# A change to a kernel

A Trainium2 kernel in raw Bass. Each change is traced through the code before it is run; then its result is given, and at the end why.

## The inputs

From the reference program:

~~~python
kernel_name = 'mk_perceiver_d2_seqx_r2_59c0d2'
~~~

The reference program's inputs, by name, type and shape:

~~~text
x: float32 [8, 128, 512]
ctx_1024: float32 [8, 2048, 512]
L0_xattn_key_down: float32 [8, 512, 64]
L0_xattn_query_down: float32 [8, 512, 64]
L0_xattn_query_down_bias: float32 [8, 1, 64]
L0_xattn_value_down: float32 [8, 512, 128]
L0_xattn_value_up: float32 [8, 128, 512]
L0_attn_Wq: float32 [512, 1024]
L0_attn_Wk: float32 [512, 1024]
L0_attn_Wv: float32 [512, 512]
L0_attn_Wo: float32 [512, 512]
L0_attn_lambda_q1: float32 [32]
L0_attn_lambda_k1: float32 [32]
L0_attn_lambda_q2: float32 [32]
L0_attn_lambda_k2: float32 [32]
L0_attn_gamma: float32 [512]
L0_attn_beta: float32 [512]
L0_ffn_Wq: float32 [512, 512]
L0_ffn_Wk: float32 [512, 512]
L0_ffn_Wv: float32 [512, 512]
L0_ffn_Wo: float32 [512, 512]
L0_ffn_g1: float32 [512]
L0_ffn_b1: float32 [512]
L0_ffn_g2: float32 [512]
L0_ffn_b2: float32 [512]
L0_ffn_Wg: float32 [512, 8]
L0_ffn_W1: float32 [8, 512, 256]
L0_ffn_W2: float32 [8, 256, 512]
L1_xattn_Wq: float32 [512, 512]
L1_xattn_bq: float32 [512]
L1_xattn_Wk: float32 [512, 512]
L1_xattn_bk: float32 [512]
L1_xattn_Wv: float32 [512, 512]
L1_xattn_bv: float32 [512]
L1_xattn_Wo: float32 [512, 512]
L1_xattn_bo: float32 [512]
L1_attn_Wq: float32 [512, 512]
L1_attn_Wk: float32 [512, 512]
L1_attn_Wv: float32 [512, 512]
L1_attn_Wo: float32 [512, 512]
L1_attn_bo: float32 [512]
L1_attn_proj: float32 [16, 128, 32]
L1_ffn_Win: float32 [512, 64]
L1_ffn_bin_: float32 [64]
L1_ffn_W1: float32 [64, 16]
L1_ffn_b1: float32 [64, 16]
L1_ffn_W2: float32 [64, 16]
L1_ffn_b2: float32 [64]
L1_ffn_Wout: float32 [64, 512]
L1_ffn_bout: float32 [512]
~~~

## The kernel

This version passes the check below. Parts that the changes do not touch are left out, as marked.

~~~python
import math
from contextlib import ExitStack
import concourse.bass as bass
from concourse import mybir
F32 = mybir.dt.float32
I32 = mybir.dt.int32
U32 = mybir.dt.uint32
ALU = mybir.AluOpType
ACT = mybir.ActivationFunctionType
AX = mybir.AxisListType
P = 128
B = 8
D = 512
DC = D // P
NK = 2048
CH = 512
NCH = NK // CH
# ... lines 18 to 26 left out
    def bank(self, key):
        return self.banks[self.at[key] % len(self.banks)]
    def count(self, turn, key):
        return turn * self.n + self.at[key] + 1
# ... lines 31 to 38 left out
        for key in order:
            done[by(key)] = self.number[key] = done.get(by(key), 0) + 1
    def bank(self, key):
        return self.banks[self.at[key] % len(self.banks)]
    def count(self, key):
        return self.number[key]
# ... lines 45 to 51 left out
class Chain:
    def __init__(self, engine, sem, per_turn=0, turn=0):
        self.engine, self.sem, self.per_turn, self.base, self.n = engine, sem, per_turn, turn * per_turn, 0
# ... lines 55 to 58 left out
    def hold(self):
        self.engine.sem_inc(self.sem, 1)
# ... lines 61 to 66 left out
    def sb(self, name, shape, dtype=F32):
        return self.ctx.enter_context(self.nc.sbuf_tensor(f"{self.phase}_{name}", shape, dtype))
    def ps(self, name, shape, dtype=F32):
        return self.ctx.enter_context(self.nc.psum_tensor(f"{self.phase}_{name}", shape, dtype))
    def sem(self, name):
        return self.ctx.enter_context(self.nc.semaphore(f"{self.phase}_{name}"))
# ... lines 73 to 94 left out
class RowStats:
    def __init__(self, s, name):
        self.stats, self.mv = s.sb(name + "_stats", [P, B, 6]), s.sb(name + "_mv", [P, B, 2])
        self.var, self.half = s.sb(name + "_var", [P, B]), s.sb(name + "_half", [P, B])
# ... lines 99 to 106 left out
    def finish(self, nc, link, batches):
        cols = slice(batches[0], batches[-1] + 1)
        var, half, tmp, y = self.var[:, cols], self.half[:, cols], self.tmp[:, cols], self.rstd[:, cols]
# ... lines 110 to 122 left out
def load(engine, dst, src, sem):
    engine.dma_start(dst, src.rearrange("(c p) n -> p c n", p=P)).then_inc(sem, 16)
# ... lines 125 to 136 left out
def wait_tiles(engine, turn, rings, fill, *reads):
    need = {}
    for key in (fill, *reads):
        ring = next(r for r in rings if key in r.at)
        count = ring.at[key] + 1 + (len(ring.banks) if key is not fill else 0)
        need[ring.out] = (ring.n, max(count, need.get(ring.out, (0, 0))[1]))
    for sem, (per_turn, count) in need.items():
        engine.wait_ge(sem, turn * per_turn + count)
def swishmax_context(nc, x_dram, x_sb, ident, ident_dram, ready, ctx_dram, ctx_t_dram, a, ahead, early):
    H, A, C = 8, 64, 128
# ... lines 147 to 175 stand in the diff
        neg_max, total, factor, scale = (s.sb(n, [P, 2, HG, NCH]) for n in ("neg_max", "total", "factor", "scale"))
        row_min, row_sum = s.sb("row_min", [P, HG]), s.sb("row_sum", [P, HG])
        bank = [s.ps(f"bank{n}", [P, CH]) for n in range(2)]
# ... lines 179 to 190 stand in the diff
        maxed = s.sem("maxed")
        exped = s.sem("exped")
        weighted = s.sem("weighted")
        summed = s.sem("summed")
        spread_out = s.sem("spread_out")
# ... lines 196 to 202 stand in the diff
            return attended[i // 2][:, i % 2]
        def side(which, c, k, m):
            if which in (S1, S2, S4):
# ... lines 206 to 301 stand in the diff
                    a22 = context[:, c, 2:4, 2 * P:]
                    s1, s2, s4 = (sides[:, c, n] for n in range(3))
# ... lines 304 to 327 stand in the diff
                    what, u = t[0], t[1]
                    e = u % 2
                    if what == "exp":
                        c, r = t[2], t[3]
                        n = u * NCH + c
                        act.wait_ge(maxed, n * HG + r + 1)
                        nc.scalar.activation(xes[:, n % XES, r, :], score[r][:], ACT.Exp, bias=neg_max[:, e, r, c:c + 1]).then_inc(exped, 1)
                    elif what == "abs":
# ... lines 336 to 344 stand in the diff
                    elif what == "values":
# ... lines 346 to 356 stand in the diff
                        nc.scalar.copy(weights_t[:, n % 2, B11:B21 + 1], ring.bank(t)[:].rearrange("p (j k q) -> p j k q", k=2, q=P)).then_inc(out_a, 1)
            @block.vector
            def _(dve):
                link = Chain(dve, chain)
                for t in dve_steps:
                    what, u = t[0], t[1]
                    e = u % 2
                    if what == "max":
                        c, r = t[2], t[3]
                        dve.wait_ge(scored, (u * NCH + c) * HG + r + 1)
                        nc.vector.tensor_reduce(neg_max[:, e, r, c:c + 1], score[r][:], AX.X, ALU.max, negate=True).then_inc(maxed, 1)
                    elif what == "weigh":
# ... lines 369 to 371 left out
                        nc.vector.tensor_tensor(xe, xe, score[r][:], ALU.mult).then_inc(weighted, 1)
                    elif what == "combine":
                        dve.wait_ge(maxed, (u + 1) * NCH * HG)
                        link(nc.vector.tensor_reduce(row_min[:], neg_max[:, e], AX.X, ALU.min))
                        nc.vector.tensor_tensor(scale[:, e], row_min[:].unsqueeze(2).broadcast_to([P, HG, NCH]), neg_max[:, e],
                                                ALU.subtract).then_inc(spread_out, 1)
                        dve.wait_ge(summed, (u + 1) * NCH * HG)
# ... lines 379 to 384 left out
                    elif what == "scale":
                        c = t[2]
                        slot = (u * NCH + c) % XES
                        for r in range(HG):
                            nc.vector.tensor_scalar(xes[:, slot, r, :], xes[:, slot, r, :], scale[:, e, r, c:c + 1], None,
                                                    ALU.mult).then_inc(scaled, 1)
# ... lines 391 to 404 stand in the diff
                        else:
                            dve.wait_ge(x_loaded, 16 * (B - 1))
                        rows_of_x.take(nc, link, range(u, B if u else 1), x_sb)
                    elif what == "norm":
                        rows_of_x.apply(nc, hidden[:], u, x_sb).then_inc(normed_x, 1)
                    else:
                        dve.wait_ge(full_d, ring.count(t))
                        if what == "turned":
                            n = u * NCH + t[2]
                            w = weights_t[:, n % 2]
                            b12, b22 = (ring.bank(t)[:, 2 * h * P:2 * (h + 1) * P].rearrange("p (k q) -> p k q", q=P) for h in range(2))
                            link(nc.vector.tensor_copy(w[:, B22], b22))
                            dve.wait_ge(out_a, ring.count(("turned", u, t[2], 0)))
                            nc.vector.tensor_tensor(w[:, T1], b12, w[:, B11], ALU.subtract)
                            link(nc.vector.tensor_tensor(w[:, T3], w[:, B22], b12, ALU.subtract))
                            dve.sem_inc(out_d, 1)
                            link(nc.vector.tensor_tensor(w[:, T2], w[:, B22], w[:, T1], ALU.subtract))
# ... lines 422 to 428 stand in the diff
                            dve.wait_ge(w_loaded["query"], 16 * 2)
                            last = nc.vector.tensor_tensor(queries_t[:, e], ring.bank(t)[:].rearrange("p (m q) -> p m q", q=P),
                                                           q_bias[:].unsqueeze(2).broadcast_to([P, NG, P]), ALU.add)
                        elif what == "output":
                            b = u // NG
                            if u % NG:
                                dve.wait_ge(out_d, ring.count(("output", u - 1)))
                            last = nc.vector.tensor_tensor(x_sb[:, b, :], x_sb[:, b, :], ring.bank(t)[:], ALU.add)
                        last.then_inc(out_d, 1)
            @block.tensor
            def _(pe):
                def evicted(key):
                    pe.wait_ge(ring.out_of(key), ring.count(key))
                for t in pe_steps:
                    what, u = t[0], t[1]
                    b, g = divmod(u, NG)
# ... lines 445 to 458 stand in the diff
                        c = t[2]
                        n = u * NCH + c
                        evicted(("turned", u, c, 0))
                        pe.wait_ge(combined, n + 1)
                        pe.wait_ge(sided, b * NCH + c + 1)
                        if c == 0 and u:
                            pe.wait_ge(values_out_a, u)
                            pe.wait_ge(values_out_d, u)
# ... lines 467 to 472 left out
                        last.then_inc(attended_chunk, 1)
                        continue
                    before = ring.before(t)
# ... lines 476 to 500 stand in the diff
                        pe.wait_ge(ready, 16)
                        for c in range(DC):
                            last = nc.tensor.transpose(bank_t[:, c * P:(c + 1) * P], hidden[:, c * P:(c + 1) * P], ident[:])
                    elif what == "query":
                        evicted(("hidden", u))
                        pe.wait_ge(w_loaded["query"], 16 * 2)
                        for m in range(NG):
                            for c in range(DC):
                                last = nc.tensor.matmul(bank_t[:, m * P:(m + 1) * P], w_query[:, c, m * P:(m + 1) * P], hidden_t[:, c, :],
                                                        start=c == 0, stop=c == DC - 1)
# ... lines 511 to 517 stand in the diff
class Ahead:
    def __init__(self, s, ctx_t_dram, w_dram, dram):
        self.stream = s.sb("stream", [P, NCH, DC, CH])
        self.w = s.sb("w", [P, DC, D])
        self.ctx_t_dram, self.w_dram, self.dram = ctx_t_dram, w_dram, dram
        self.w_loaded = s.sem("w_loaded")
# ... lines 524 to 529 left out
    def load(self, engine, j):
        b, c = AHEAD[j]
        engine.dma_start(self.stream[:, j % 2], self.ctx_t_dram[b * NCH + c]
                         .rearrange("(t p) k -> p t k", p=P)).then_inc(self.landed[j % 2], 16)
    def store(self, engine, j):
        engine.dma_start(self.dram[j], self.staged[:, j % 2].rearrange("p g k d -> p (g k d)")).then_inc(self.stored[j % 2], 16)
def token_attention(nc, phase, x_sb, source, ident, a, twin, finish, ahead, chunks, early):
    H, HD = 16, 32
    STREAMS = 2 if twin else 1
    DQ = STREAMS * D
    QT = DQ // P
    SR = P // HD
    SETS = QT // SR
    NG = H // SR
    SCALE = 1.0 / math.sqrt(HD)
    LAMBDA_INIT = 0.8 - 0.6 * math.exp(-0.3 * (12 - 1))
    with ExitStack() as ctx:
# ... lines 547 to 549 left out
        hidden = s.sb("hidden", [P, 2, D])
        hidden_t = s.sb("hidden_t", [P, 2, DC, P])
        queries_t = s.sb("queries_t", [P, 2, QT, P])
        keys_t = s.sb("keys_t", [P, 2, QT, P])
# ... lines 554 to 563 left out
        total = s.sb("total", [P, 2, SR, SR])
# ... lines 565 to 571 left out
        score = [s.ps(f"score{r}", [P, CH]) for r in range(SR)]
        loaded = s.sem("loaded")
        w_loaded, w_loads = s.sem("w_loaded"), 16 * (3 if twin else 4)
        normed_x = s.sem("normed_x")
        full_a, out_a = s.sem("full_a"), s.sem("out_a")
        full_d, out_d = s.sem("full_d"), s.sem("out_d")
# ... lines 578 to 595 left out
        spare = [("ahead", j, k) for j in chunks for k in range(DC)]
# ... lines 597 to 640 left out
        pe_steps = [x for t in range(B + 2) for x in pe_slot(t)]
        act_steps = [x for t in range(B + 2) for x in act_slot(t)]
        dve_steps = [("norm", 0)] + [x for t in range(B + 2) for x in dve_slot(t)]
        pool_steps = [("norm", 0)] * (not twin) + [x for t in range(B + 2) for x in pool_slot(t)]
        BY_SCALAR = {("query", 0), ("query", 1), ("value", 0), ("turned", 0), ("turned", 2)} | {("ahead", k) for k in range(DC)}
        tiles = [t for t in pe_steps if t[0] != "score"]
# ... lines 647 to 649 left out
        with nc.Block() as block:
            @block.sync
            def _(sp):
# ... lines 653 to 662 left out
                for j in chunks:
                    if j + 2 < len(AHEAD):
                        sp.wait_ge(full_a, ring_a.count(0, ("ahead", j, DC - 1)))
                        ahead.load(sp, j + 2)
                    sp.wait_ge(out_a, ring_a.landed(0, ("ahead", j, DC - 1)))
                    ahead.store(sp, j)
            @block.scalar
            def _(act):
                act.sem_inc(out_a, 2)
# ... lines 672 to 674 left out
                for t in act_steps:
# ... lines 676 to 689 left out
                    act.wait_ge(full_a, ring_a.count(0, t))
# ... lines 691 to 701 left out
                    last.then_inc(out_a, 1)
            @block.vector
            def _(dve):
                dve.sem_inc(out_d, 2)
# ... lines 706 to 724 left out
                for t in dve_steps:
# ... lines 726 to 757 left out
                    dve.wait_ge(full_d, ring_d.count(0, t))
# ... lines 759 to 800 left out
            def _(pe):
                def evicted(key):
                    r = ring_a if key in ring_a.at else ring_d
                    pe.wait_ge(r.out, r.landed(0, key))
                for t in pe_steps:
                    what, b, n = t
                    if what == "score":
# ... lines 808 to 812 left out
                        for i in range(SR):
                            for r in range(SR):
                                rows = slice(r * HD, (r + 1) * HD)
# ... lines 816 to 866 left out
def experts(nc, x_sb, mid, ident, a, ahead, chunks, later):
    E, F = 8, 256
    TURNS = 2
    NB = B // TURNS
    FT = E * F // P
    FE = F // P
    with ExitStack() as ctx:
# ... lines 874 to 881 left out
        inner_t = s.sb("inner_t", [P, FT, NB * P])
# ... lines 883 to 902 left out
        full_a, out_a = s.sem("full_a"), s.sem("out_a")
        full_d, out_d = s.sem("full_d"), s.sem("out_d")
# ... lines 905 to 911 left out
        spare = [("ahead", j, k) for j in chunks for k in range(DC)]
# ... lines 913 to 1051 left out
                            wait_tiles(pe, i, (ring_a, ring_d), t, ("inner", e * FE), ("inner", e * FE + 1))
# ... lines 1053 to 1057 left out
def softmax_context(nc, x_sb, ident, a, ahead, own, later):
    H, HD = 16, 32
    HG = P // HD
    NG = H // HG
    NU = B * NG
    SCALE = 1.0 / math.sqrt(HD)
    KEYS, VALUES, EXPS = 8, 10, 6
    with ExitStack() as ctx:
# ... lines 1066 to 1070 left out
        context_t = ahead.stream
        keys_t = s.sb("keys_t", [P, KEYS, CH])
# ... lines 1073 to 1075 left out
        queries_t = s.sb("queries_t", [P, 2, NG, P])
        heads_t = s.sb("heads_t", [P, 2, NG, P])
        hidden = s.sb("hidden", [P, D])
        hidden_t = s.sb("hidden_t", [P, DC, P])
        rows_of_x = RowStats(s, "x")
        neg_max, total, factor, scale = (s.sb(n, [P, 2, HG, NCH]) for n in ("neg_max", "total", "factor", "scale"))
        row_min, row_sum = s.sb("row_min", [P, HG]), s.sb("row_sum", [P, HG])
        bank = [s.ps(f"bank{n}", [P, CH]) for n in range(3)]
        attended = s.ps("attended", [P, P])
        score = [s.ps(f"score{r}", [P, CH]) for r in range(HG)]
        loaded = s.sem("loaded")
        w_loaded = {"k": own.loaded["k"], "q": own.loaded["q"], "v": ahead.w_loaded, "o": s.sem("loaded_o")}
        normed_x = s.sem("normed_x")
        ctx_t_landed = own.ctx_t_landed
        full_a, out_a = s.sem("full_a"), s.sem("out_a")
        full_d, out_d = s.sem("full_d"), s.sem("out_d")
# ... lines 1092 to 1097 left out
        attended_chunk, heads_out = s.sem("attended_chunk"), s.sem("heads_out")
# ... lines 1099 to 1101 left out
        LAG = NCH + 1
# ... lines 1103 to 1115 left out
        def act_step(n):
            u, c = divmod(n, NCH)
            out = [("exp", u, c, r) for r in range(HG)] * (u < NU)
            out += [("turned", u - 1, c, r) for r in range(HG) if turned_by_scalar(u - 1, c, r)] * (1 <= u <= NU)
            return out + [("value", u + 1, c)] * (u + 1 < NU and (u + 1, c) not in load_no) + [("factor", u)] * (c == NCH - 1 and u < NU)
        def dve_step(n):
            u, c = divmod(n, NCH)
            b, g = divmod(u, NG)
            out = [("max", u, c, r) for r in range(HG)] * (u < NU) + [("key", u + 1, c)] * (u + 1 < NU)
            out += [("turned", u - 1, c, r) for r in range(HG) if not turned_by_scalar(u - 1, c, r)] * (1 <= u <= NU)
            if c < NCH - 1:
                out += [("scale", u - 1, c + 1)] * (1 <= u <= NU)
            else:
                out += [("combine", u), ("scale", u, 0)] * (u < NU)
            out += [("heads", (n - LAG) // NCH)] * (n - LAG >= 0 and (n - LAG) % NCH == NCH - 1)
            out += [("norm", b + 1)] * (g == 1 and c == 0 and b + 1 < B)
            out += [("later", b - 1)] * (g == 1 and c == 2 and b >= 1)
            out += [("hidden", b + 1)] * (g == 2 and c == 1 and b + 1 < B) + [("query", b + 1)] * (g == 2 and c == 2 and b + 1 < B)
            return out + [("output", b - 1)] * (g == 1 and c == 1 and b >= 1)
        STEPS = NU * NCH + LAG
        first_tiles = [(what, 0, c) for c in range(NCH) for what in ("key", "value") if what == "key" or (0, c) not in load_no]
        pe_steps = first_tiles + [("hidden", 0), ("query", 0)] + [t for n in range(STEPS) for t in pe_step(n)] + [("output", B - 1)]
        act_steps = first_tiles + [t for n in range(STEPS) for t in act_step(n)]
        dve_steps = [("norm", 0), ("hidden", 0), ("query", 0)]
        dve_steps += [t for n in range(STEPS) for t in dve_step(n)] + [("output", B - 1)]
        ring = SharedRing(bank, [t for t in pe_steps if t[0] not in ("score", "attend")],
                          {"a": full_a, "d": full_d}, {"a": out_a, "d": out_d},
                          lambda t: "a" if t[0] == "value" or t in first_tiles or t[0] == "turned" and turned_by_scalar(*t[1:]) else "d")
# ... lines 1144 to 1265 left out
                def evicted(key):
                    pe.wait_ge(ring.out_of(key), ring.count(key))
# ... lines 1268 to 1345 left out
def kernel_attention(nc, x_sb, ident, a, own, later):
    H, HD, M = 16, 32, 128
    HG = P // HD
    NG = H // HG
# ... lines 1350 to 1358 left out
        hidden = s.sb("hidden", [P, 2, D])
# ... lines 1360 to 1372 left out
        bank = [s.ps(f"bank{n}", [P, CH]) for n in range(4)]
        score = [s.ps(f"score{r}", [P, CH]) for r in range(HG)]
        bias_loaded, grouped = s.sem("bias_loaded"), s.sem("grouped")
        w_loaded = own.loaded
        ones_set = s.sem("ones_set")
        normed_x = s.sem("normed_x")
        full_a, out_a = s.sem("full_a"), s.sem("out_a")
        full_d, out_d = s.sem("full_d"), s.sem("out_d")
# ... lines 1381 to 1414 left out
        pe_steps = [x for t in range(B + 2) for x in pe_slot(t)]
        act_steps = [x for t in range(B + 2) for x in act_slot(t)]
        dve_steps = [("norm", 0)] + [x for t in range(B + 2) for x in dve_slot(t)]
        BY_SCALAR = {("value", 0), ("features_t", 0), ("features_t", 2), ("hidden", 0), ("num", 0), ("sums", 1)}
        ring = SharedRing(bank, [t for t in pe_steps if t[0] != "score"], {"a": full_a, "d": full_d}, {"a": out_a, "d": out_d},
                          lambda t: "a" if (t[0], t[2]) in BY_SCALAR else "d")
# ... lines 1421 to 1544 left out
                def evicted(key):
                    pe.wait_ge(ring.out_of(key), ring.count(key))
# ... lines 1547 to 1623 left out
class NetWeights:
    M, INNER = 64, 16
# ... lines 1626 to 1635 left out
        self.rows = RowStats(s, "x")
# ... lines 1637 to 1639 left out
    def load(self, sp):
        a, M = self.a, self.M
        sp.wait_ge(self.zeroed, 1)
        for half in range(2):
            rows = slice(half * M, (half + 1) * M)
            units_of = slice(half * self.UNITS, (half + 1) * self.UNITS)
            sp.dma_start(self.w_in[:, :, rows], a["Win"].rearrange("(c p) m -> p c m", p=P)).then_inc(self.loaded, 16)
            sp.dma_start(self.bias_in[rows, :], a["bin"].unsqueeze(1)).then_inc(self.loaded, 16)
            for dst, name in ((self.w1, "W1"), (self.b1, "b1"), (self.w2, "W2")):
                sp.dma_start(dst[rows, :], a[name][:, units_of]).then_inc(self.loaded, 16)
            sp.dma_start(self.w_out[rows, :], a["Wout"]).then_inc(self.loaded, 16)
        sp.dma_start(self.b2[0:M, :], a["b2"].unsqueeze(1)).then_inc(self.loaded, 16)
        sp.dma_start(self.bias_out[:], broadcast(a["bout"])).then_inc(self.loaded, 16)
def scalar_nets(nc, x_sb, out_dram, ident, own):
    TURNS = 2
    NB = B // TURNS
# ... lines 1656 to 1658 left out
        hidden = s.sb("hidden", [P, B, D])
# ... lines 1660 to 1668 left out
        full_a, out_a = s.sem("full_a"), s.sem("out_a")
        full_d, out_d = s.sem("full_d"), s.sem("out_d")
        set_up, relued, summed, stored = s.sem("set_up"), s.sem("relued"), s.sem("summed"), s.sem("stored")
# ... lines 1672 to 1769 left out
        self.stream, self.ctx_t_dram = ahead.stream, ctx_t_dram
        self.dram = {n: a["w" + n] for n in "kq"}
        self.loaded = {n: s.sem("context_loaded_" + n) for n in "kq"}
        self.ctx_t_landed = [s.sem(f"ctx_t_landed{c}") for c in range(NCH)]
    def load_context_t(self, engine, b, c):
        engine.dma_start(self.stream[:, c], self.ctx_t_dram[b * NCH + c]
                         .rearrange("(t p) k -> p t k", p=P)).then_inc(self.ctx_t_landed[c], 16)
# ... lines 1777 to 1782 left out
        self.rows = RowStats(s, "features")
    def load(self, sp, name):
        load(sp, self.w[name], self.a["w" + name], self.loaded[name])
# ... lines 1786 to 1795 left out
        ahead = Ahead(Space(nc, ctx, "ahead"), t["context_t"], t["L1_xattn_Wv"], ahead_dram)
# ... lines 1797 to 1827 left out
    context = a.pop("ctx_1024")
# ... lines 1829 to 1854 left out
~~~

## The check

Each version is built for the chip and then run in the instruction-level simulator with its race detector on. The run must end, and the outputs must be finite and agree with the reference within bounds. A version can fail by a data race, a semaphore race, a deadlock, NaN or inf, wrong values, a read of memory that it has not written, or a refusal by the build. The simulator fills memory that was never written with NaN and refuses most reads of bytes that still belong to an earlier tile. The race detector takes semaphore waits and drains, with what follows from them, as order. Queue order serves between TensorE's matmuls and transposes, except in the row-tile case below; on another engine it does not order a compute instruction's write after an earlier compute instruction's read, whatever the distance. It also counts as data races, when nothing orders them, two engines on one PSUM bank and 32-partition quadrant, reads included; two matmuls from different row tiles of one tiling mode into one bank and quadrant; and two Pool instructions in which different Q7 cores both read or both write the same 16 partitions, the cores being counted from each operand's start partition. A wait on an engine's compute instruction covers its earlier compute instructions. Most reads of SBUF or PSUM bytes last written under another tensor's name are refused, padding included.

## Change 1, to the kernel above

~~~diff
--- before.py
+++ after.py
@@ -147,29 +147,36 @@
     HG = P // A
     NG = H // HG
     NU = B * NG
-    KEYS, XES = 6, 5
+    NQ = NU // 2
+    ODD_KEYS, XES = 5, 5
     A11, A12, A22, S1, S2, S3, S4 = range(7)
     B11, B21, B22, T1, T3, T2, T4 = range(7)
     PRODUCTS = ((A11, B11), (A12, B21), (S4, B22), (S1, T1), (S3, T3), (S2, T2), (A22, T4))
+    P1, P2, P3, P5, P7, P6, P4 = range(7)
+    KEY_TILES = ((P1, P6), (P7, P5), (P2, P3), (P4,))
     with ExitStack() as ctx:
         s = Space(nc, ctx, "swishmax")
         w_key = ahead.w
         w_query = s.sb("w_query", [P, DC, H * A])
         q_bias = s.sb("q_bias", [P, DC])
-        down = s.sb("down", [P, 2, HG, DC, C])
-        up = s.sb("up", [P, 2, HG, D])
+        down = s.sb("down", [P, HG, DC, C])
+        up = s.sb("up", [P, HG, D])
         context = s.sb("context", [P, NCH, DC, D])
         sides = s.sb("sides", [P, NCH, 3, 2, D // 2])
-        context_t = ahead.stream
-        keys_t = s.sb("keys_t", [P, KEYS, CH])
+        context_t = [ahead.stream[:, 2 * n] for n in range(2)]
+        spare = [ahead.stream[:, 2 * n + 1].rearrange("p c k -> p (c k)") for n in range(2)]
+        context_sides = [t[:, 0:3 * D].rearrange("p (s k n) -> p s k n", k=2, n=2 * P) for t in spare]
+        first_sum, u2, u3, u4 = (t[:, 3 * D + 2 * P * n:3 * D + 2 * P * (n + 1)] for t in spare for n in range(2))
+        key_sides = s.sb("key_sides", [P, NG // 2, 3, 2, P])
+        keys_t = s.sb("keys_t", [P, NCH + ODD_KEYS, CH])
         xes = s.sb("xes", [P, XES, HG, CH])
-        unused = s.sb("unused", [P, HG, CH])
+        unused = s.sb("unused", [P, CH])
         weights_t = s.sb("weights_t", [P, 2, 7, 2, P])
         queries_t = s.sb("queries_t", [P, 2, NG, P])
         values_t = s.sb("values_t", [P, DC, HG, P])
-        pair = s.sb("pair", [P, 2, 2, P])
+        first_product = s.sb("first_product", [P, 2, P])
         partial = s.sb("partial", [P, 3, 2, P])
-        inner_t = s.sb("inner_t", [P, 2, HG, P])
+        inner_t = s.sb("inner_t", [P, HG, P])
         hidden = s.sb("hidden", [P, D])
         hidden_t = s.sb("hidden_t", [P, DC, P])
         rows_of_x = RowStats(s, "x")
@@ -179,12 +186,13 @@
         attended = [s.ps(f"attended{n}", [P, 2, 2, P]) for n in range(4)]
         score = [s.ps(f"score{r}", [P, CH]) for r in range(HG)]
         w_loaded = {name: s.sem("loaded_" + name) for name in ("first_key", "key", "query")}
-        slab_landed = [s.sem(f"slab_landed{n}") for n in range(2)]
+        slab_landed = s.sem("slab_landed")
         sided, combined = s.sem("sided"), s.sem("combined")
+        key_sided, ctx_t_sided, first_copied = s.sem("key_sided"), s.sem("ctx_t_sided"), s.sem("first_copied")
         first_x_loaded, x_loaded = s.sem("first_x_loaded"), s.sem("x_loaded")
         normed_x = s.sem("normed_x")
         ctx_landed = [s.sem(f"ctx_landed{c}") for c in range(NCH)]
-        ctx_t_landed = [s.sem(f"ctx_t_landed{c}") for c in range(NCH)]
+        ctx_t_landed = [s.sem(f"ctx_t_landed{n}") for n in range(2)]
         full_a, out_a = s.sem("full_a"), s.sem("out_a")
         full_d, out_d = s.sem("full_d"), s.sem("out_d")
         scored = s.sem("scored")
@@ -196,7 +204,7 @@
         factored = s.sem("factored")
         scaled = s.sem("scaled")
         attended_chunk = s.sem("attended_chunk")
-        values_out_a, values_out_d, values_out_p = s.sem("values_out_a"), s.sem("values_out_d"), s.sem("values_out_p")
+        values_out_a, values_out_d = s.sem("values_out_a"), s.sem("values_out_d")
         chain, chain_pool = s.sem("chain"), s.sem("chain_pool")
         LAG = NCH + 1
         def product(i):
@@ -206,96 +214,139 @@
                 return sides[:, c, (S1, S2, S4).index(which), k, m * P:(m + 1) * P]
             lower, right = which in (A12, A22), which in (A22, S3)
             return context[:, c, 2 * lower + k, 2 * right * P + m * P:2 * right * P + (m + 1) * P]
+        def key_side(which, p, k):
+            if which in (S1, S2, S4):
+                return key_sides[:, p, (S1, S2, S4).index(which), k, :]
+            lower, right = which in (A12, A22), which in (A22, S3)
+            g = 2 * p + (0 if right else 1)
+            return w_key[:, 2 * lower + k, g * P:(g + 1) * P]
+        def context_side(which, n, k):
+            if which in (T1, T2, T4):
+                return context_sides[n][:, (T1, T2, T4).index(which), k, :]
+            lower, right = which in (B21, B22), which in (B22, T3)
+            return context_t[n][:, 2 * lower + k, 2 * right * P:2 * (right + 1) * P]
+        def keys_of(u, c):
+            q = u // 2
+            return keys_t[:, NCH + (q * NCH + c) % ODD_KEYS if u % 2 else c, :]
+        def prod(q, c):
+            return [("prod", q, c, i) for i in range(4)]
+        def key_tiles(n):
+            if n < 1 or (n - 1) // (2 * NCH) + 1 >= NQ:
+                return [], []
+            q, (c, half) = (n - 1) // (2 * NCH) + 1, divmod((n - 1) % (2 * NCH), 2)
+            tiles = prod(q, c)[2 * half:2 * half + 2]
+            return tiles[:1], tiles[1:]
+        def first_keys(n):
+            return {0: (prod(0, 1), prod(0, 2)), 1: (prod(0, 3), [])}.get(n, ([], []))
         def pe_step(n):
             u, c = divmod(n, NCH)
             b, g = divmod(u, NG)
-            out = [("key", 0, c + 1)] * (u == 0 and c + 1 < NCH) + [("score", u, c)] * (u < NU)
-            key, turned = [("key", u + 1, c)] * (u + 1 < NU), [("turned", u - 1, c, r) for r in range(HG)] * (1 <= u <= NU)
+            early_keys, late_keys = first_keys(n)
+            key, key_late = key_tiles(n)
+            turned = [("turned", u - 1, c, r) for r in range(HG)] * (1 <= u <= NU)
+            out = early_keys + [("score", u, c)] * (u < NU) + late_keys
             out += key + turned if n <= LAG else turned[:1] + key + turned[1:]
-            out += [("attend", (n - LAG) // NCH, (n - LAG) % NCH)] * (0 <= n - LAG < NU * NCH)
+            out += [("attend", (n - LAG) // NCH, (n - LAG) % NCH)] * (0 <= n - LAG < NU * NCH) + key_late
             out += [("inner", (n - LAG) // NCH - 1)] * (n - LAG >= NCH and (n - LAG) % NCH == 0)
             out += [("output", (n - LAG) // NCH - 1)] * (n - LAG >= NCH and (n - LAG) % NCH == 1)
             return out + [("hidden", b + 1)] * (g == 2 and c == 1 and b + 1 < B) + [("query", b + 1)] * (g == 2 and c == 2 and b + 1 < B)
+        def firsts(tiles):
+            return [t for t in tiles if t[3] == 0]
         def act_step(n):
             u, c = divmod(n, NCH)
-            out = [("key", 0, c + 1)] * (u == 0 and c + 1 < NCH)
-            key, turned = [("key", u + 1, c)] * (u + 1 < NU), [("turned", u - 1, c, 0)] * (1 <= u <= NU)
+            early_keys, late_keys = first_keys(n)
+            key, key_late = key_tiles(n)
+            turned = [("turned", u - 1, c, 0)] * (1 <= u <= NU)
+            out = firsts(early_keys)
             if n <= LAG:
-                out += [("exp", u, c, r) for r in range(HG)] * (u < NU) + key + turned
+                out += [("exp", u, c, r) for r in range(HG)] * (u < NU) + firsts(late_keys + key) + turned
             else:
-                out += [("exp", u, c, 0)] * (u < NU) + turned + [("exp", u, c, 1)] * (u < NU) + key
+                out += [("exp", u, c, 0)] * (u < NU) + turned + [("exp", u, c, 1)] * (u < NU) + firsts(key)
             out += [("abs", u, c, r) for r in range(HG)] * (u < NU)
             out += [("factor", u)] * (c == NCH - 1 and u < NU)
             return out + [("values", (n - LAG) // NCH, 0)] * (n - LAG >= 0 and (n - LAG) % NCH == NCH - 1)
         def dve_step(n):
             u, c = divmod(n, NCH)
             b, g = divmod(u, NG)
-            out = [("max", u, c, r) for r in range(HG)] * (u < NU) + [("weigh", u, c, r) for r in range(HG)] * (u < NU)
-            out += [("turned", u - 1, c, 1)] * (1 <= u <= NU)
+            early_keys, late_keys = first_keys(n)
+            key, key_late = key_tiles(n)
+            out = early_keys + [("max", u, c, r) for r in range(HG)] * (u < NU) + [("weigh", u, c, r) for r in range(HG)] * (u < NU)
+            out += late_keys + key + [("turned", u - 1, c, 1)] * (1 <= u <= NU)
             if c < NCH - 1:
                 out += [("scale", u - 1, c + 1)] * (1 <= u <= NU)
             else:
                 out += [("combine", u), ("scale", u, 0)] * (u < NU)
-            out += [("inner", (n - LAG) // NCH - 1)] * (n - LAG >= NCH and (n - LAG) % NCH == 0)
+            out += key_late + [("inner", (n - LAG) // NCH - 1)] * (n - LAG >= NCH and (n - LAG) % NCH == 0)
             out += [("output", (n - LAG) // NCH - 1)] * (n - LAG >= NCH and (n - LAG) % NCH == 1)
             out += [("values", (n - LAG) // NCH, 1)] * (n - LAG >= 0 and (n - LAG) % NCH == NCH - 1)
             out += [("stats", 1)] * (n == 1) + [("norm", b + 1)] * (g == 1 and c == 2 and b + 1 < B)
             return out + [("hidden", b + 1)] * (g == 2 and c == 1 and b + 1 < B) + [("query", b + 1)] * (g == 2 and c == 2 and b + 1 < B)
         STEPS = NU * NCH + LAG + 1
-        pe_steps = [("key", 0, 0), ("hidden", 0), ("query", 0)]
+        pe_steps = prod(0, 0) + [("hidden", 0), ("query", 0)]
         pe_steps += [t for n in range(STEPS) for t in pe_step(n)] + [("output", NU - 1)]
-        act_steps = [("key", 0, 0)] + [t for n in range(STEPS) for t in act_step(n)]
-        dve_steps = [("stats", 0), ("norm", 0), ("hidden", 0), ("query", 0)] + [t for n in range(STEPS) for t in dve_step(n)] + [("output", NU - 1)]
+        act_steps = firsts(prod(0, 0)) + [t for n in range(STEPS) for t in act_step(n)]
+        dve_steps = [("key_sides", 0), ("stats", 0), ("norm", 0)] + prod(0, 0) + [("hidden", 0), ("query", 0), ("key_sides", 1)] + [t for n in range(STEPS) for t in dve_step(n)] + [("output", NU - 1)]
         ring = SharedRing(bank, [t for t in pe_steps if t[0] not in ("score", "attend")],
                           {"a": full_a, "d": full_d}, {"a": out_a, "d": out_d},
-                          lambda t: "a" if t[0] == "key" or t[0] == "turned" and t[3] == 0 else "d")
+                          lambda t: "a" if t[0] == "turned" and t[3] == 0 else "d")
         with nc.Block() as block:
             @block.sync
             def _(sp):
-                def load_context_t(b, c):
-                    sp.dma_start(context_t[:, c], ctx_t_dram[b * NCH + c].rearrange("(t p) k -> p t k", p=P)).then_inc(ctx_t_landed[c], 16)
-                load(sp, w_key[:, :, 0:P], a["key_down"][:, 0:P], w_loaded["first_key"])
+                def load_context_t(q, c):
+                    n = q * NCH + c
+                    if n >= 2:
+                        last = ("prod", (n - 2) // NCH, (n - 2) % NCH, 3)
+                        sp.wait_ge(full_d, ring.count(last))
+                    sp.dma_start(context_t[n % 2], ctx_t_dram[q // 2 * NCH + c].rearrange("(t p) k -> p t k", p=P)).then_inc(ctx_t_landed[n % 2], 16)
+                def load_context(b, c):
+                    if b:
+                        sp.wait_ge(attended_chunk, (b * NG - 1) * NCH + c + 1)
+                    sp.dma_start(context[:, c], ctx_dram[b * NCH + c].rearrange("(k p) d -> p k d", p=P)).then_inc(ctx_landed[c], 16)
+                def load_slab(u):
+                    g = u % NG
+                    if u:
+                        sp.wait_ge(full_d, ring.count(("output", u - 1)))
+                    for r in range(HG):
+                        sp.dma_start(down[:, r], a["value_down"][HG * g + r].rearrange("(t p) c -> p t c", p=P)).then_inc(slab_landed, 16)
+                    sp.dma_start(up[:], a["value_up"][HG * g:HG * g + HG].rearrange("h c d -> c h d")).then_inc(slab_landed, 16)
+                load(sp, w_key[:, :, 0:2 * P], a["key_down"][:, 0:2 * P], w_loaded["first_key"])
                 load_context_t(0, 0)
                 sp.dma_start(x_sb[:, 0, :], x_dram[0]).then_inc(first_x_loaded, 16)
                 sp.dma_start(ident[:], ident_dram).then_inc(ready, 16)
+                load_context_t(0, 1)
                 load(sp, w_query[:], a["query_down"], w_loaded["query"])
                 sp.dma_start(q_bias[:], a["query_bias"]).then_inc(w_loaded["query"], 16)
-                load_context_t(0, 1)
-                load(sp, w_key[:, :, P:], a["key_down"][:, P:], w_loaded["key"])
+                load(sp, w_key[:, :, 2 * P:], a["key_down"][:, 2 * P:], w_loaded["key"])
+                load_context_t(0, 2)
                 for b in range(1, B):
                     sp.dma_start(x_sb[:, b, :], x_dram[b]).then_inc(x_loaded, 16)
-                for c in range(2, NCH):
-                    load_context_t(0, c)
-                def load_slab(u):
-                    g = u % NG
-                    for r in range(HG):
-                        sp.dma_start(down[:, u % 2, r], a["value_down"][HG * g + r].rearrange("(t p) c -> p t c", p=P)).then_inc(slab_landed[u % 2], 16)
-                    sp.dma_start(up[:, u % 2], a["value_up"][HG * g:HG * g + HG].rearrange("h c d -> c h d")).then_inc(slab_landed[u % 2], 16)
-                for n in range(NU * NCH):
-                    u, c = divmod(n, NCH)
-                    b, g = divmod(u, NG)
-                    if g == NG - 2 and b + 1 < B:
-                        sp.wait_ge(full_a, ring.count(("key", u + 1, c)))
-                        load_context_t(b + 1, c)
-                    if c == NCH - 1:
-                        if u >= 2:
-                            sp.wait_ge(full_d, ring.count(("output", u - 2)))
+                load_context(0, 0)
+                load_context_t(0, 3)
+                load_context(0, 1)
+                load_context_t(1, 0)
+                load_context(0, 2)
+                load_context_t(1, 1)
+                load_context(0, 3)
+                load_slab(0)
+                for n in range(STEPS):
+                    m = n // 2 + 1 + NCH
+                    if n % 2 == 0 and m >= NCH + 2 and m < NQ * NCH:
+                        load_context_t(m // NCH, m % NCH)
+                    b, c = divmod(n - 1, NG * NCH)
+                    if n > 1 and 1 <= b < B and c < NCH:
+                        load_context(b, c)
+                    u, c = divmod(n - 6, NCH)
+                    if u >= 1 and c == 0 and u < NU:
                         load_slab(u)
-                    if u == NU - 2 and c < 2:
-                        sp.wait_ge(full_a, ring.count(("key", NU - 1, c)))
-                        ahead.load(sp, c)
-                sp.wait_ge(full_a, ring.count(("key", NU - 1, NCH - 1)))
+                last = ("prod", NQ - 1, NCH - 1, 3)
+                sp.wait_ge(out_d, ring.count(last))
+                for c in range(2):
+                    ahead.load(sp, c)
                 load(sp, ahead.w[:], ahead.w_dram, ahead.w_loaded)
                 load(sp, early.tile, early.dram, early.loaded)
             @block.gpsimd
             def _(pool):
                 link = Chain(pool, chain_pool)
-                def fetch(b, c):
-                    if b:
-                        pool.wait_ge(attended_chunk, (b * NG - 1) * NCH + c + 1)
-                    else:
-                        pool.wait_ge(ctx_t_landed[NCH - 2], 16)
-                    pool.dma_start(context[:, c], ctx_dram[b * NCH + c].rearrange("(k p) d -> p k d", p=P)).then_inc(ctx_landed[c], 16)
                 def combine_sides(b, c):
                     pool.wait_ge(ctx_landed[c], 16 * (b + 1))
                     a11, a12, a21 = context[:, c, 0:2, 0:2 * P], context[:, c, 2:4, 0:2 * P], context[:, c, 0:2, 2 * P:]
@@ -304,24 +355,32 @@
                     link(nc.gpsimd.tensor_tensor(s1, a21, a22, ALU.add))
                     link(nc.gpsimd.tensor_tensor(s2, s1, a11, ALU.subtract))
                     link(nc.gpsimd.tensor_tensor(s4, a12, s2, ALU.subtract))
-                    nc.gpsimd.tensor_tensor(a21, a11, a21, ALU.subtract).then_inc(sided, 1)
-                def first_value(u):
-                    pool.wait_ge(values_out_a, u + 1)
-                    nc.gpsimd.tensor_tensor(values_t[:, 0:2, 0, :], pair[:, 0], pair[:, 1], ALU.add).then_inc(values_out_p, 1)
-                for b in range(B):
-                    fetch(b, 0)
-                    fetch(b, 1)
-                    combine_sides(b, 0)
-                    fetch(b, 2)
-                    combine_sides(b, 1)
-                    fetch(b, 3)
-                    if b:
-                        first_value(b * NG - 1)
-                    combine_sides(b, 2)
-                    combine_sides(b, 3)
-                    for g in range(NG - 1):
-                        first_value(b * NG + g)
-                first_value(NU - 1)
+                    link(nc.gpsimd.tensor_tensor(a21, a11, a21, ALU.subtract))
+                    pool.sem_inc(sided, 1)
+                def combine_context_t(q, c):
+                    n = q * NCH + c
+                    pool.wait_ge(ctx_t_landed[n % 2], 16 * (n // 2 + 1))
+                    raw = context_t[n % 2]
+                    b11, b12, b21, b22 = raw[:, 0:2, 0:2 * P], raw[:, 0:2, 2 * P:], raw[:, 2:4, 0:2 * P], raw[:, 2:4, 2 * P:]
+                    t1, t2, t4 = (context_sides[n % 2][:, k] for k in range(3))
+                    link(nc.gpsimd.tensor_tensor(t1, b12, b11, ALU.subtract))
+                    link(nc.gpsimd.tensor_tensor(t2, b22, t1, ALU.subtract))
+                    link(nc.gpsimd.tensor_tensor(b12, b22, b12, ALU.subtract))
+                    link(nc.gpsimd.tensor_tensor(t4, t2, b21, ALU.subtract))
+                    pool.sem_inc(ctx_t_sided, 1)
+                for c in range(NCH):
+                    combine_context_t(0, c)
+                    if c:
+                        combine_sides(0, c - 1)
+                combine_context_t(1, 0)
+                combine_sides(0, NCH - 1)
+                for n in range(NU * NCH):
+                    m = (n + 1) // 2 + NCH
+                    if n % 2 and m < NQ * NCH:
+                        combine_context_t(m // NCH, m % NCH)
+                    b, c = divmod(n - 2, NG * NCH)
+                    if n > 2 and 1 <= b and c < NCH:
+                        combine_sides(b, c)
             @block.scalar
             def _(act):
                 for t in act_steps:
@@ -336,9 +395,9 @@
                         c, r = t[2], t[3]
                         n = u * NCH + c
                         act.wait_ge(weighted, n * HG + r + 1)
-                        if n:
-                            act.wait_ge(summed, (n - 1) * HG + r + 1)
-                        nc.scalar.activation(unused[:, r, :], xes[:, n % XES, r, :], ACT.Abs, accum_out=total[:, e, r, c:c + 1]).then_inc(summed, 1)
+                        if n or r:
+                            act.wait_ge(summed, n * HG + r)
+                        nc.scalar.activation(unused[:], xes[:, n % XES, r, :], ACT.Abs, accum_out=total[:, e, r, c:c + 1]).then_inc(summed, 1)
                     elif what == "factor":
                         act.wait_ge(spread_out, u + 1)
                         nc.scalar.activation(factor[:, e], scale[:, e], ACT.Exp).then_inc(factored, 1)
@@ -346,11 +405,13 @@
                         act.wait_ge(attended_chunk, (u + 1) * NCH)
                         if u:
                             act.wait_ge(values_out_d, u)
-                            act.wait_ge(values_out_p, u)
-                        nc.scalar.copy(pair[:], attended[0][:]).then_inc(values_out_a, 1)
-                    elif what == "key":
-                        act.wait_ge(full_a, ring.count(t))
-                        nc.scalar.copy(keys_t[:, (u * NCH + t[2]) % KEYS, :], ring.bank(t)[:]).then_inc(out_a, 1)
+                        nc.scalar.copy(first_product[:], product(P1)).then_inc(values_out_a, 1)
+                    elif what == "prod":
+                        c = t[2]
+                        act.wait_ge(full_d, ring.count(t))
+                        if u or c:
+                            act.wait_ge(out_d, ring.count(("prod", u - (c == 0), (c - 1) % NCH, 2)))
+                        nc.scalar.copy(first_sum, ring.bank(t)[:, 0:2 * P]).then_inc(first_copied, 1)
                     elif what == "turned":
                         n, r = u * NCH + t[2], t[3]
                         act.wait_ge(full_a, ring.count(t))
@@ -391,14 +452,43 @@
                     elif what == "values":
                         dve.wait_ge(attended_chunk, (u + 1) * NCH)
                         dve.wait_ge(values_out_a, u + 1)
-                        p3, p5, p7, p6, p4 = (product(i) for i in range(2, 7))
-                        u2, u3, u4 = (partial[:, i] for i in range(3))
-                        link(nc.vector.tensor_tensor(u2, pair[:, 0], p6, ALU.add))
-                        nc.vector.tensor_tensor(u3, u2, p7, ALU.add)
-                        link(nc.vector.tensor_tensor(u4, u2, p5, ALU.add))
-                        nc.vector.tensor_tensor(values_t[:, 0:2, 1, :], u4, p3, ALU.add)
-                        nc.vector.tensor_tensor(values_t[:, 2:4, 0, :], u3, p4, ALU.subtract)
-                        nc.vector.tensor_tensor(values_t[:, 2:4, 1, :], u3, p5, ALU.add).then_inc(values_out_d, 1)
+                        v2, v3, v4 = (partial[:, i] for i in range(3))
+                        link(nc.vector.tensor_tensor(v2, first_product[:], product(P6), ALU.add))
+                        nc.vector.tensor_tensor(values_t[:, 0:2, 0, :], first_product[:], product(P2), ALU.add)
+                        nc.vector.tensor_tensor(v3, v2, product(P7), ALU.add)
+                        link(nc.vector.tensor_tensor(v4, v2, product(P5), ALU.add))
+                        nc.vector.tensor_tensor(values_t[:, 0:2, 1, :], v4, product(P3), ALU.add)
+                        nc.vector.tensor_tensor(values_t[:, 2:4, 0, :], v3, product(P4), ALU.subtract)
+                        nc.vector.tensor_tensor(values_t[:, 2:4, 1, :], v3, product(P5), ALU.add).then_inc(values_out_d, 1)
+                    elif what == "key_sides":
+                        p = u
+                        dve.wait_ge(w_loaded["key" if p else "first_key"], 16)
+                        a11, a12, a21, a22 = (w_key[:, 2 * k:2 * k + 2, g * P:(g + 1) * P] for g in (2 * p + 1, 2 * p) for k in range(2))
+                        s1, s2, s4 = (key_sides[:, p, n] for n in range(3))
+                        link(nc.vector.tensor_tensor(s1, a21, a22, ALU.add))
+                        link(nc.vector.tensor_tensor(s2, s1, a11, ALU.subtract))
+                        nc.vector.tensor_tensor(s4, a12, s2, ALU.subtract)
+                        nc.vector.tensor_tensor(a21, a11, a21, ALU.subtract).then_inc(key_sided, 1)
+                    elif what == "prod":
+                        c, i = t[2], t[3]
+                        dve.wait_ge(full_d, ring.count(t))
+                        halves_of = [ring.bank(t)[:, 0:2 * P], ring.bank(t)[:, 2 * P:4 * P]]
+                        even, odd = keys_of(2 * u, c), keys_of(2 * u + 1, c)
+                        if i == 0:
+                            dve.wait_ge(first_copied, u * NCH + c + 1)
+                            last = nc.vector.tensor_tensor(u2, first_sum, halves_of[1], ALU.add)
+                        elif i == 1:
+                            dve.wait_ge(out_d, ring.count(("prod", u, c, 0)))
+                            link(nc.vector.tensor_tensor(u3, u2, halves_of[0], ALU.add))
+                            nc.vector.tensor_tensor(u4, u2, halves_of[1], ALU.add)
+                            last = nc.vector.tensor_tensor(even[:, 2 * P:], u3, halves_of[1], ALU.add)
+                        elif i == 2:
+                            dve.wait_ge(out_d, ring.count(("prod", u, c, 1)))
+                            nc.vector.tensor_tensor(odd[:, 0:2 * P], first_sum, halves_of[0], ALU.add)
+                            last = nc.vector.tensor_tensor(odd[:, 2 * P:], u4, halves_of[1], ALU.add)
+                        else:
+                            last = nc.vector.tensor_tensor(even[:, 0:2 * P], u3, halves_of[0], ALU.subtract)
+                        last.then_inc(out_d, 1)
                     elif what == "stats":
                         if u == 0:
                             dve.wait_ge(first_x_loaded, 16)
@@ -422,7 +512,7 @@
                             nc.vector.tensor_tensor(w[:, T4], w[:, T2], w[:, B21], ALU.subtract).then_inc(combined, 1)
                             continue
                         elif what == "inner":
-                            last = nc.vector.tensor_copy(inner_t[:, e], ring.bank(t)[:, 0:HG * P].rearrange("p (h q) -> p h q", q=P))
+                            last = nc.vector.tensor_copy(inner_t[:], ring.bank(t)[:, 0:HG * P].rearrange("p (h q) -> p h q", q=P))
                         elif what == "hidden":
                             last = nc.vector.tensor_copy(hidden_t[:], ring.bank(t)[:].rearrange("p (c q) -> p c q", q=P))
                         elif what == "query":
@@ -445,14 +535,14 @@
                     if what == "score":
                         c = t[2]
                         n = u * NCH + c
-                        evicted(("key", u, c))
+                        evicted(("prod", u // 2, c, 3))
                         if c == 0 and g == 0:
                             evicted(("query", b))
                         for r in range(HG):
                             rows = slice(r * A, (r + 1) * A)
                             if n:
                                 pe.wait_ge(weighted, (n - 1) * HG + r + 1)
-                            nc.tensor.matmul(score[r][:], queries_t[rows, b % 2, g, :], keys_t[rows, n % KEYS, :],
+                            nc.tensor.matmul(score[r][:], queries_t[rows, b % 2, g, :], keys_of(u, c)[rows, :],
                                              start=True, stop=True).then_inc(scored, 1)
                         continue
                     if what == "attend":
@@ -476,25 +566,26 @@
                     if before is not None:
                         evicted(before)
                     bank_t = ring.bank(t)
-                    if what == "key":
-                        c = t[2]
-                        pe.wait_ge(w_loaded["key" if g else "first_key"], 16)
-                        pe.wait_ge(ctx_t_landed[c], 16 * (b + 1))
-                        for k in range(DC):
-                            last = nc.tensor.matmul(bank_t[:], w_key[:, k, g * P:(g + 1) * P], context_t[:, c, k, :],
-                                                    start=k == 0, stop=k == DC - 1)
+                    if what == "prod":
+                        c, n = t[2], u * NCH + t[2]
+                        pe.wait_ge(key_sided, u % 2 + 1)
+                        pe.wait_ge(ctx_t_sided, n + 1)
+                        for i, which in enumerate(KEY_TILES[t[3]]):
+                            left, right = PRODUCTS[which]
+                            for k in range(2):
+                                last = nc.tensor.matmul(bank_t[:, 2 * i * P:2 * (i + 1) * P], key_side(left, u % 2, k), context_side(right, n % 2, k),
+                                                        start=i == 0 and k == 0, stop=which == KEY_TILES[t[3]][-1] and k == 1)
                     elif what == "turned":
                         n, r = u * NCH + t[2], t[3]
                         pe.wait_ge(scaled, n * HG + r + 1)
                         for k in range(DC):
                             last = nc.tensor.transpose(bank_t[:, k * P:(k + 1) * P], xes[:, n % XES, r, k * P:(k + 1) * P], ident[:])
                     elif what == "inner":
-                        pe.wait_ge(values_out_p, u + 1)
                         pe.wait_ge(values_out_d, u + 1)
-                        pe.wait_ge(slab_landed[u % 2], 16 * (HG + 1) * (u // 2 + 1))
+                        pe.wait_ge(slab_landed, 16 * (HG + 1) * (u + 1))
                         for r in range(HG):
                             for m in range(DC):
-                                last = nc.tensor.matmul(bank_t[:, r * P:(r + 1) * P], down[:, u % 2, r, m, :],
+                                last = nc.tensor.matmul(bank_t[:, r * P:(r + 1) * P], down[:, r, m, :],
                                                         values_t[:, m, r, :], start=m == 0, stop=m == DC - 1)
                     elif what == "hidden":
                         pe.wait_ge(normed_x, u + 1)
@@ -511,7 +602,7 @@
                     elif what == "output":
                         evicted(("inner", u))
                         for r in range(HG):
-                            last = nc.tensor.matmul(bank_t[:], inner_t[:, u % 2, r, :], up[:, u % 2, r, :], start=r == 0, stop=r == HG - 1)
+                            last = nc.tensor.matmul(bank_t[:], inner_t[:, r, :], up[:, r, :], start=r == 0, stop=r == HG - 1)
                     last.then_inc(ring.full_of(t), 1)
 AHEAD = [(b, c) for b in range(B) for c in (0, 2)][:14]
 AHEAD_TWIN, AHEAD_PLAIN = 7, 5
~~~

### Trace

1. Hunks in order.
 - Buffers: `down`, `up`, `inner_t` lose their double buffer, `unused` shrinks, `pair` becomes `first_product`. `context_t` becomes stream slots 0 and 2; slots 1 and 3 hold `context_sides`, `first_sum`, `u2..u4`. `key_sides` is new; `keys_t` has 4+5 slots.
 - Semaphores: one `slab_landed`, two `ctx_t_landed`; new `key_sided`, `ctx_t_sided`, `first_copied`; `values_out_p` goes.
 - Step lists: `key` tiles become four `prod` tiles per unit pair and chunk, all on ring "d".
 - sync: context loads move here from Pool. Pool: `combine_context_t`, new order.
 - ACT: `abs`, `values`, `prod`. DVE: `values`, `key_sides`, `prod`, `inner`. PE: `score`, `prod`, `inner`, `output`.

2. Space. `key_sides` is 2*3*2*128*4 = 6 KiB and `keys_t` grows 6 KiB. Savings: `down` 4, `up` 4, `inner_t` 1, `unused` 2, `pair` 1 KiB. The net is zero. Spare: 3*512 + 2*256 = 2048 = DC*CH, an exact fit.

3. Does the algebra hold? `key_side` puts row 1 at g=2p+1 and row 2 at g=2p; `key_sides` unpacks a11,a12 from 2p+1 and a21,a22 from 2p, and S3 replaces a21, where `key_side(S3)` reads. T3 replaces b12, where `context_side(T3)` reads. Tiles (P1,P6),(P7,P5),(P2,P3),(P4): u2=P1+P6, u3=u2+P7, u4=u2+P5; even right = u3+P5, odd left = P1+P2, odd right = u4+P3, even left = u3-P4. These are C22, C11, C12, C21. `values` keeps the same formulas, with P5=3, P7=4, P6=5, P4=6 as in the old unpacking.

4. PSUM flags. `start=i == 0 and k == 0` clears the bank's bits once. P6's columns 256-511 then find clear bits, so k=0 overwrites and k=1 adds. This is the PSUM page's idiom in the Trainium skill for two groups on disjoint columns. Each DVE operation takes at most one PSUM input; the other is `first_sum`, `u2`, `u3` or `u4` in SBUF.

5. Do ACT and DVE collide on a prod bank? ACT copies half 0 after `full_d`; DVE waits `first_copied >= u*NCH+c+1` before reading half 1. PE's next write waits `out_d` of DVE's instruction, which follows ACT's copy. Closed by `first_copied`.

6. Does ring order agree? PE's "d" tiles per step run: early, late, key, turned 1, key_late, inner, output, hidden, query. DVE runs the same sequence among its other work. The prologue has prod(0,0), hidden 0, query 0 on both. So `out_d` and `full_d` counts match; ring "a" keeps only turned 0.

7. DVE queue order does not cover write after read. u2 rewritten at the next chunk: ACT waits `out_d` of the previous chunk's tile 2 before copying, and DVE waits for that copy, so tile 1's reads are over. u3 and u4 rewritten in tile 1: `out_d` of this chunk's tile 0 covers the previous tiles 2 and 3. u3 is linked before its read; u4 is covered by tile 2's wait on tile 1. `partial` is reused after `attended_chunk`, behind PE's `values_out_d` wait.

8. `keys_t` slots. prod(q,c) runs in steps 8(q-1)+1+2c and the one after. Even slot c was read by score(2q-2,c) at step 8(q-1)+c, earlier on PE. Odd chunk m=4q+c is written at step 2m-6. m=5 is written at step 4, and chunk 0 is read by score(1,0) at step 4, issued before the key tile. m=9: written at 12, chunk 4 read at 12, again score first. m=10: 14 against 13. DVE's `full_d` wait covers the score. In the other direction, score waits `("prod", u // 2, c, 3)`, the chunk's last tile; prod(q,3) ends at step 8q and score(2q,3) is at 8q+3.

9. `context_t`. SP reloads chunk n after `full_d` of chunk n-2's tile 3. Pool waits `16*(n//2+1)`, so its writes to `context_sides[n%2]` follow PE's reads too. PE waits `ctx_t_sided >= n+1` after a linked chain. Only one DMA is in flight per semaphore.

10. Start-up deadlock? SP's load of (0,2) waits prod(0,0), which needs the first key weights, x 0 and chunk (0,0), all issued earlier. (0,3) waits prod(0,1), behind `ident` and query, also issued earlier. (1,0) waits prod(0,2): Pool's chunk (0,2) follows only sides(0,0), whose load precedes (0,3). (1,1) waits prod(0,3), and Pool's (0,3) follows sides(0,1), already loaded. No cycle.

11. Steady state and end. SP at even n loads m=n/2+5 after prod m-2, in PE steps n-1 and n. load_context(b,c) at n=16b+1+c waits attend(4b-1,c), PE step 16b+1+c. Pool forms sides at 16b+2+c and PE needs them at 16b+5+c. Pool's chunk at odd n feeds PE step n+2. load_slab(u) at n=4u+6 waits output(u-1), at PE step 4u+6; inner(u) is at 4u+9. The last slab, u=31, is at n=130 < 134; the last chunk, 63, at n=116. Each wait points to an earlier PE step.

12. Single buffers. `down` and `up`: output(u-1) follows inner(u-1) on PE, and SP waits its `full_d`. `inner_t`: DVE waits `full_d` of inner(u), after output(u-1). `unused`: ACT waits `summed >= n*HG+r`, exactly the earlier abs count. `values_t`: inner(u-1) precedes attend(u,3), and DVE waits `attended_chunk (u+1)*NCH`. `first_product`: ACT waits `values_out_d >= u`.

13. ACT against PE: for n>LAG, PE runs score, turned 0, key, turned 1; ACT runs exp 0, turned, exp 1, first key, abs. turned 0 needs `scaled` from the preceding DVE step; exp 1 lets weigh finish; DVE's key tile then meets ACT's copy. key_late never holds a tile 0, so ACT misses none.

14. Hand-over. `ahead.load` writes stream slots 0 and 1, the latter holding `first_sum`, `u2` and `context_sides[0]`. SP waits `out_d` of prod(15,3,3), after DVE's last read; that instruction waited on PE's last prod. `w_key` is free by the same wait. The omitted attend lines show no use of removed names that can be checked.

15. The riskiest new access is DVE's rewrite of `u2`/`u3` beside earlier reads; ACT's wait on tile 2 and DVE's own `out_d` wait close it. The slot reuse at m=5 and m=9 is tight but ordered by score's issue before the key tile. No fault remains among the printed lines, so the forecast is a pass.

Verdict before the run: it passes the check (chance of passing: 83 in 100).

### Result

The version passed the check. It also gave the right result on a Trainium2 chip.

## Why change 1 passed

A near version deadlocked:

~~~text
DeadlockException: Deadlock detected!
simulate(): machine quiescent with 25 timeline(s) still parked — deadlock:
  Core 0: PE waits for PL, PL waits for SP, SP waits for PE.
  Core 0: PE is stuck at I-8252 (Matmult, kernel.py:576): swishmax_ctx_t_sided (Sem124) is 6 and must be >= 7. PL I-488 (EventSemaphore, just before kernel.py:366) would add 1, but comes 4 instructions after I-480, where PL is stuck; 57 more instructions would add to it.
  Core 0: PL is stuck at I-480 (TensorTensor, kernel.py:366): swishmax_ctx_t_landed0 (Sem133) i
~~~

From that version to this one:

~~~diff
--- before.py
+++ after.py
@@ -329,10 +329,10 @@
                 load_context(0, 3)
                 load_slab(0)
-                for n in range(NU * NCH):
-                    m = n // 2 + 3 + NCH
-                    if n % 2 and m >= NCH + 2 and m < NQ * NCH:
+                for n in range(STEPS):
+                    m = n // 2 + 1 + NCH
+                    if n % 2 == 0 and m >= NCH + 2 and m < NQ * NCH:
                         load_context_t(m // NCH, m % NCH)
                     b, c = divmod(n - 1, NG * NCH)
-                    if n > 1 and 1 <= b and c < NCH:
+                    if n > 1 and 1 <= b < B and c < NCH:
                         load_context(b, c)
                     u, c = divmod(n - 6, NCH)
@@ -376,6 +376,6 @@
                 combine_sides(0, NCH - 1)
                 for n in range(NU * NCH):
-                    m = n // 2 + 1 + NCH
-                    if n % 2 == 0 and m > NCH and m < NQ * NCH:
+                    m = (n + 1) // 2 + NCH
+                    if n % 2 and m < NQ * NCH:
                         combine_context_t(m // NCH, m % NCH)
                     b, c = divmod(n - 2, NG * NCH)
~~~

The place easiest to break is the joint between the hand-written start-up loads and the sync loop. Start-up ends with `load_context_t(1, 1)`, chunk 5, so the loop must start at chunk 6 and skip none. In this version `m = n // 2 + 1 + NCH` under `n % 2 == 0` gives 5 at n=0, dropped by `m >= NCH + 2`, then 6 at n=2, 7 at n=4, up to 63 at n=116.

In the near version `m = n // 2 + 3 + NCH` under `n % 2` gives 7 at n=1 and 8 at n=3; chunk 6 is never loaded. Pool's chunk 6 needs `16 * (n // 2 + 1)` = 64 on `ctx_t_landed[0]`, but chunks 0, 2 and 4 bring 48. PE for prod chunk 6 waits `ctx_t_sided` at 7 and finds 6, as the message prints. Chunk 8 would add the missing 16, but SP first waits for prod chunk 6 tile 3. That closes the printed PE, PL, SP cycle; the message is cut before SP's instruction, so SP's exact wait is likely.

The rule comes from the code: these cumulative waits need every chunk loaded, in order. The passing loop runs to STEPS = 134 so that slab 31 loads at n=130; `b < B` then stops `load_context` for b=8 at n=129 to 132.

The trace in hindsight. Step 11 decided it: its formulas, m=n/2+5 at even n and Pool's chunk at odd n feeding PE step n+2, recount correctly, as do 16b+1+c, 4u+6 and 130 < 134. It gave the last chunk, 63 at n=116, but did not write out the first trip, n=2 with m=6 following start-up's chunk 5, which is where the near version failed. Step 10's start-up orders recount too.

Step 14 rested partly on the omitted attend lines, as it said. The pass settles for the checker the key slot reuse of step 8, the scratch rewrites of step 7 and the hand-over of step 14; the separate chip run gave the right result.

To carry over. When a change splits cumulative-semaphore loads between a hand-written start-up list and a loop, write out the loop's first index after its guard and check that it continues the list with no chunk skipped, then check the consumer's count against it.
